# A change to a kernel

A Trainium2 kernel in raw Bass. Each change is traced through the code before it is run; then its result is given, and at the end why.

## The inputs

From the reference program:

~~~python
kernel_name = 'mk_cond_resid_d4_seqx_r4_e9dcd7'
~~~

The reference program's inputs, by name, type and shape:

~~~text
x: float32 [128, 64, 256]
itok_B_0_7: int32 [128]
condB_deltat: float32 [128]
itok_B_0_63: int32 [128]
L0_cond_weight: float32 [8, 256, 256]
L0_cond_bias: float32 [8, 256]
L1_cond_amplitudes: float32 [64]
L1_cond_frequencies: float32 [64]
L2_cond_W: float32 [64, 256, 256]
L2_cond_b: float32 [64, 256]
L3_cond_wi: float32 [1024, 256]
L3_cond_wo: float32 [256, 1024]
L3_cond_common_wi_a: float32 [16, 256]
L3_cond_common_wi_b: float32 [1024, 16]
L3_cond_common_wo_a: float32 [16, 1024]
L3_cond_common_wo_b: float32 [256, 16]
L3_cond_experts_wi_a: float32 [8, 16, 256]
L3_cond_experts_wi_b: float32 [8, 1024, 16]
L3_cond_experts_wo_a: float32 [8, 16, 1024]
L3_cond_experts_wo_b: float32 [8, 256, 16]
~~~

## The kernel

This version passes the check below. Parts that the changes do not touch are left out, as marked.

~~~python
from contextlib import ExitStack
import numpy as np
import concourse.bass as bass
from concourse import mybir
FP32 = mybir.dt.float32
F32R = mybir.dt.float32r
BF16 = mybir.dt.bfloat16
I32 = mybir.dt.int32
ALU = mybir.AluOpType
ACT = mybir.ActivationFunctionType
P = 128
BATCH, SEQ, D = 128, 64, 256
F = 1024
EXPERTS, RANK = 8, 16
CATEGORIES = 64
SPG = 4
GT = SPG * SEQ
GROUPS = BATCH // SPG
TILES = GT // P
HALVES = D // P
FT = F // P
PAIRS = FT // 2
PARTS = 3
PRODUCTS = [(2, 0), (0, 2), (1, 1), (1, 0), (0, 1), (0, 0)]
ALPHA = 2.0
def stack_constants():
    place = np.zeros((P, 2, PARTS, P), np.float32)
    for q, (w_part, a_part) in enumerate(PRODUCTS):
        for r in range(RANK):
            place[r::RANK, 0, a_part, RANK * q + r] = 1.0
            place[r::RANK, 1, w_part, RANK * q + r] = 1.0
    return place.reshape(P, 2, PARTS * P)
def small_constants():
    small = np.zeros((P, 1 + EXPERTS), np.float32)
    small[:, 0] = np.arange(P)
    for e in range(EXPERTS):
        small[RANK * e:RANK * (e + 1), 1 + e] = 1.0
    return small
def cond_resid_kernel(nc, x, experts, delta_t, cats, w0, b0, amplitudes, frequencies, w2, b2, wi, wo,
                      common_wi_a, common_wi_b, common_wo_a, common_wo_b,
                      experts_wi_a, experts_wi_b, experts_wo_a, experts_wo_b,
                      identity, place, small, out):
    x_rows = x.rearrange("b s d -> (b s) d").rearrange("(q t p) d -> q p t d", t=TILES, p=P)
    out_rows = out.rearrange("b s d -> (b s) d").rearrange("(q t p) d -> q p t d", t=TILES, p=P)
    rotation_dram = nc.dram_tensor("rotation_scratch", (2, BATCH * SEQ), FP32, kind="Internal").ap()
    ctx = ExitStack()
    with ctx:
        def sb(name, shape, dtype=FP32, stack=ctx):
            return stack.enter_context(nc.sbuf_tensor(name, shape, dtype))
        def sem(name):
            return ctx.enter_context(nc.semaphore(name))
        ident = sb("ident", [P, P])
        small_sb = sb("small_sb", [P, 1 + EXPERTS])
# ... lines 54 to 61 left out
        bias = sb("bias", [P, 2 * HALVES, BATCH])
        index_given = sb("index_given", [1, 2, BATCH], I32)
        index = sb("index", [1, 2, BATCH], I32)
# ... lines 65 to 68 left out
        scratch = ExitStack()
        wi_nat = sb("wi_nat", [P, FT, D], FP32, scratch)
        wo_nat = sb("wo_nat", [P, HALVES, F], FP32, scratch)
        w0_nat = sb("w0_nat", [P, EXPERTS, HALVES, D], FP32, scratch)
        ia_nat = sb("ia_nat", [P, D], FP32, scratch)
        ib_nat = sb("ib_nat", [P, FT, P], FP32, scratch)
        oa_nat = sb("oa_nat", [P, F], FP32, scratch)
        ob_nat = sb("ob_nat", [P, HALVES, P], FP32, scratch)
        cia = sb("cia", [RANK, D], FP32, scratch)
        cib_nat = sb("cib_nat", [P, FT, RANK], FP32, scratch)
        coa = sb("coa", [RANK, F], FP32, scratch)
        cob_nat = sb("cob_nat", [P, HALVES, RANK], FP32, scratch)
        cia2 = sb("cia2", [RANK, D], FP32, scratch)
        coa2 = sb("coa2", [RANK, F], FP32, scratch)
        cib_t = sb("cib_t", [RANK, F], FP32, scratch)
        cob_t = sb("cob_t", [RANK, D], FP32, scratch)
        rest = sb("rest", [P, 2, 512], FP32, scratch)
        b0_nat = sb("b0_nat", [EXPERTS, D], FP32, scratch)
        b2_nat = sb("b2_nat", [CATEGORIES, D], FP32, scratch)
        index_all = sb("index_all", [CATEGORIES, 2, BATCH], I32, scratch)
        index_f = sb("index_f", [CATEGORIES, 2, BATCH], FP32, scratch)
        one_hot = sb("one_hot", [CATEGORIES, 2, BATCH], FP32, scratch)
        rot = sb("rot", [P, 14, SEQ], FP32, scratch)
        dt_sb = sb("dt_sb", [P, 1], FP32, scratch)
        place_sb = sb("place_sb", [P, 2, PARTS * P], FP32, scratch)
        put = sb("put", [P, EXPERTS, PARTS * P], BF16, scratch)
        ib_parts = sb("ib_parts", [P, PARTS, F], BF16, scratch)
        ob_parts = sb("ob_parts", [P, PARTS, D], BF16, scratch)
        scratch.close()
        w0_stage = sb("w0_stage", [P, SPG, PARTS, HALVES * D], BF16)
        w2_parts = sb("w2_parts", [P, SPG, PARTS, HALVES * D], BF16)
# ... lines 100 to 119 left out
        banks = [ctx.enter_context(nc.psum_tensor(f"bank{n}", [P, 512], FP32)) for n in range(8)]
        def halves(bank):
            return bank[:, :].rearrange("p (h t) -> p h t", h=HALVES)
# ... lines 123 to 129 left out
        in_index = sem("in_index")
        index_ready = sem("index_ready")
# ... lines 132 to 136 left out
        in_wi = sem("in_wi")
        in_wo = sem("in_wo")
        in_bias = sem("in_bias")
        in_place = sem("in_place")
# ... lines 141 to 151 left out
        pre_high = sem("pre_high")
        pre_rest = sem("pre_rest")
        pre_mid = sem("pre_mid")
        pre_low = sem("pre_low")
# ... lines 156 to 167 left out
        stack1_full = sem("stack1_full")
# ... lines 169 to 191 left out
        stack1_done = sem("stack1_done")
# ... lines 193 to 200 left out
        w2_split = [sem(f"w2_split{s}") for s in range(SPG)]
        w0_staged = sem("w0_staged")
        ib_staged = sem("ib_staged")
        ob_staged = sem("ob_staged")
        pick_staged = sem("pick_staged")
        SPLIT2, SPLIT3, COPY = "two float32r parts", "three bfloat16 parts", "a copy"
        JOBS = []
        W0, WI, WO = ([(how, name, n) for n in range(count)] for how, name, count in
                      ((SPLIT3, "w0", EXPERTS), (SPLIT2, "wi", 4), (SPLIT2, "wo", FT // 2)))
        JOBS += W0[0:2] + [(COPY, "cib", 0), (COPY, "cib", 1), (COPY, "cob", 0)]
        JOBS += [WI[0], W0[2], WI[1], W0[3], WI[2], (SPLIT2, "ia", 0), WI[3], W0[4], WO[0], W0[5]]
        JOBS += [(SPLIT2, "oa", 0), WO[1], W0[6], (SPLIT2, "oa", 1), WO[2], W0[7]]
        JOBS += [(SPLIT3, "ib", 0), WO[3], (SPLIT3, "ib", 1), (COPY, "bias", 0), (SPLIT3, "ob", 0)]
        def job(name, n=0):
            return [i for i, (_, *which) in enumerate(JOBS) if which == [name, n]][0]
        THREES = [j for j in range(len(JOBS)) if JOBS[j][0] == SPLIT3]
        RESTS = [sum(JOBS[i][0] != COPY for i in range(j + 1)) for j in range(len(JOBS))]
        MID_LAG, LOW_LAG = 1, 2
        def job_views(j):
            how, name, n = JOBS[j]
            bank = banks[j % 8]
            if name == "w0":
                return bank[:, :], [w0_parts[:, n, q, :] for q in range(PARTS)]
            if name == "ia":
                return bank[:, 0:256].rearrange("p (h e) -> p h e", h=HALVES), (ia_hi[:], ia_lo[:])
            if name == "oa":
                t = slice(4 * n, 4 * n + 4)
                return bank[:, :].rearrange("p (k e) -> p k e", k=4), (oa_hi[:, t, :], oa_lo[:, t, :])
            if name == "ib":
                return bank[:, :], [ib_parts[:, q, 512 * n:512 * (n + 1)] for q in range(PARTS)]
            if name == "ob":
                return bank[:, 0:D], [ob_parts[:, q, :] for q in range(PARTS)]
            if name == "cib":
                return bank[0:RANK, :], (cib_t[:, 512 * n:512 * (n + 1)],)
            if name == "cob":
                return bank[0:RANK, 0:D], (cob_t[:, :],)
            if name == "bias":
                return bank[:, :].rearrange("p (h b) -> p h b", h=2 * HALVES), (bias[:],)
            if name == "wi":
                k, c = n // 2, slice(512 * (n % 2), 512 * (n % 2) + 512)
                return bank[:, :], (wi_hi[:, k, c], wi_lo[:, k, c])
            if name == "wo":
                t = slice(2 * n, 2 * n + 2)
                return bank[:, :].rearrange("p (k d) -> p k d", k=2), (wo_hi[:, t, :], wo_lo[:, t, :])
        SP, SCALAR, VECTOR = mybir.EngineType.SP, mybir.EngineType.Activation, mybir.EngineType.DVE
        def job_rest(j):
            columns = D if JOBS[j][1] == "ob" else 512
            return rest[:, THREES.index(j) % 2, 0:columns]
        def stack_banks(e):
            return banks[2 + 2 * (e % 2)], banks[3 + 2 * (e % 2)], banks[6 + e % 2]
        def group_indices(engine, which, q):
            _, values = nc.values_load_multi_w_load_instructions(
                index[0:1, which, bass.ds(SPG * q, SPG)], engines=(engine,), min_val=0,
                max_val=(EXPERTS, CATEGORIES)[which] - 1,
                skip_runtime_bounds_check_because="VectorE clamped the indices to this range")
            return values
        block = ctx.enter_context(nc.Block())
        @block.sync
        def _(sp):
            def load_w0(e):
                sp.dma_start(w0_nat[:, e], w0[e].rearrange("(h p) d -> p h d", p=P)).then_inc(in_w0[e], 16)
            def load_lora_b(e):
                columns = slice(RANK * e, RANK * (e + 1))
                sp.dma_start(ib_nat[:, :, columns],
                             experts_wi_b[e].rearrange("(t p) r -> p t r", p=P)).then_inc(in_lora_b, 16)
                sp.dma_start(ob_nat[:, :, columns],
                             experts_wo_b[e].rearrange("(t p) r -> p t r", p=P)).then_inc(in_lora_b, 16)
            sp.dma_start(ident[:], identity).then_inc(in_ident, 16)
            for e in range(4):
                load_w0(e)
            sp.dma_start(dt_sb[:], delta_t.rearrange("(b o) -> b o", o=1)).then_inc(in_rot, 16)
            sp.dma_start(rot[:, 0, :], amplitudes.partition_broadcast(P)).then_inc(in_rot, 16)
            sp.dma_start(rot[:, 1, :], frequencies.partition_broadcast(P)).then_inc(in_rot, 16)
            sp.dma_start(ia_nat[:], experts_wi_a.rearrange("e r d -> (e r) d")).then_inc(in_ia, 16)
            sp.dma_start(oa_nat[:], experts_wo_a.rearrange("e r f -> (e r) f")).then_inc(in_oa, 16)
            for e in range(4, EXPERTS):
                load_w0(e)
            sp.dma_start(index_given[:, 0, :], experts.rearrange("(o b) -> o b", o=1)).then_inc(in_index, 16)
            sp.dma_start(index_given[:, 1, :], cats.rearrange("(o b) -> o b", o=1)).then_inc(in_index, 16)
            for e in range(EXPERTS):
                load_lora_b(e)
            sp.dma_start(x_sb[:], x_rows[0]).then_inc(x_in, 16)
            def load_w2(q, s, category):
                sp.dma_start(w2_raw[:, s, :].rearrange("p (h d) -> p h d", h=HALVES),
                             w2[bass.ds(category, 1)].rearrange("o (h p) d -> p (o h) d", p=P)
                             ).then_inc(w2_in[s], 16)
            def load_rotation(q):
                sp.dma_start(rotation[:], rotation_dram[:, bass.ds(GT * q, GT)].partition_broadcast(P)
                             ).then_inc(rotation_in, 16)
            sp.wait_ge(index_ready, 1)
            categories = group_indices(SP, 1, 0)
            for s in range(SPG):
                load_w2(0, s, categories[s])
            sp.wait_ge(rot_trig, 1)
            sp.dma_start(rotation_dram[0].rearrange("(b s) -> b s", s=SEQ), rot[:, 12, :]).then_inc(rot_saved, 16)
            sp.dma_start(rotation_dram[1].rearrange("(b s) -> b s", s=SEQ), rot[:, 13, :]).then_inc(rot_saved, 16)
            sp.wait_ge(rot_saved, 32)
            load_rotation(0)
            def load_x(q):
                sp.wait_ge(x_turned, q)
                sp.dma_start(x_sb[:], x_rows[bass.ds(q, 1)].rearrange("o p t d -> p (o t) d")).then_inc(x_in, 16)
            def load_categories(q):
                categories = group_indices(SP, 1, q)
                for s in range(SPG):
                    sp.wait_ge(w2_split[s], q)
                    load_w2(q, s, categories[s])
            def load_factors(q):
                sp.wait_ge(y0_sin_done, q)
                load_rotation(q)
            def store(g):
                sp.wait_ge(out_taken, g + 2)
                sp.dma_start(out_rows[bass.ds(g, 1)].rearrange("o p t d -> p (o t) d"), out_sb[:]
                             ).then_inc(out_stored, 16)
# ... lines 314 to 324 left out
            for g in range(GROUPS - 3, GROUPS):
                store(g)
            sp.wait_ge(out_stored, 16 * (GROUPS + 1))
        @block.gpsimd
        def _(pool):
            steps = [0]
            def then(instruction):
                steps[0] += 1
                instruction.then_inc(rot_step, 1)
                pool.wait_ge(rot_step, steps[0])
            TWO_PI = 2.0 * np.pi
            ROUND = 1.5 * 2.0 ** 23
# ... lines 337 to 339 left out
            LIMIT = 3.1415925
# ... lines 341 to 343 left out
            for at, offset, shift in ((4, 0.0, 0.0), (5, 0.25, 0.5 * np.pi)):
                angle = 8 if at == 4 else 9
                then(nc.gpsimd.tensor_scalar(rot[:, at, :], rot[:, 3, :], float(1.0 / TWO_PI), offset, ALU.mult, ALU.add))
                then(nc.gpsimd.tensor_scalar(rot[:, 6, :], rot[:, at, :], ROUND, None, ALU.add))
                then(nc.gpsimd.tensor_scalar(rot[:, 7, :], rot[:, 6, :], -ROUND, None, ALU.add))
                before = rot[:, 3, :]
                for piece, to in ((C1, at), (C2, at), (C3, at)):
                    then(nc.gpsimd.tensor_scalar(rot[:, 6, :], rot[:, 7, :], -piece, None, ALU.mult))
                    then(nc.gpsimd.tensor_tensor(rot[:, to, :], rot[:, 6, :], before, ALU.add))
                    before = rot[:, to, :]
                then(nc.gpsimd.tensor_scalar(rot[:, 6, :], rot[:, at, :], shift, LIMIT, ALU.add, ALU.min))
                last = nc.gpsimd.tensor_scalar(rot[:, angle, :], rot[:, 6, :], -LIMIT, None, ALU.max)
                if at == 4:
                    then(last)
            last.then_inc(rot_angles, 1)
            pool.wait_ge(in_place, 32)
            for e in range(EXPERTS):
                nc.gpsimd.tensor_scalar(put[:, e, :], place_sb[:, 1, :], small_sb[:, 1 + e:2 + e], None, ALU.mult)
                last = nc.gpsimd.tensor_scalar(pick[:, e, :], place_sb[:, 0, :], small_sb[:, 1 + e:2 + e], ALPHA, ALU.mult, ALU.mult)
            last.then_inc(pick_done, 1)
            pool.wait_ge(rot_sines, 1)
            then(nc.gpsimd.tensor_tensor(rot[:, 4, :], rot[:, 2, :], rot[:, 11, :], ALU.mult))
            nc.gpsimd.tensor_scalar(rot[:, 12, :], rot[:, 4, :], 1.0, None, ALU.add)
            nc.gpsimd.tensor_tensor(rot[:, 13, :], rot[:, 2, :], rot[:, 10, :], ALU.mult).then_inc(rot_trig, 1)
            def w2_take_high(q):
                for s in range(SPG):
                    pool.wait_ge(w2_high[s], q + 1)
                    nc.gpsimd.tensor_tensor(w2_raw[:, s, :], w2_raw[:, s, :], w2_parts[:, s, 0, :],
                                            ALU.subtract).then_inc(w2_rested[s], 1)
            def w2_take_mid(q):
                for s in range(SPG):
                    pool.wait_ge(w2_mid[s], q + 1)
                    nc.gpsimd.tensor_tensor(w2_parts[:, s, 2, :], w2_raw[:, s, :], w2_parts[:, s, 1, :],
                                            ALU.subtract).then_inc(w2_split[s], 1)
            def add_bias2(q):
# ... lines 379 to 383 left out
            w2_take_high(0)
            w2_take_mid(0)
            add_bias2(0)
            w2_take_high(1)
            w2_take_mid(1)
            add_bias2(1)
            with pool.Fori(0, GROUPS - 2) as g:
                w2_take_high(g + 2)
                w2_take_mid(g + 2)
                add_bias2(g + 2)
        @block.scalar
        def _(act):
            act.dma_start(cib_nat[:], common_wi_b.rearrange("(t p) r -> p t r", p=P)).then_inc(in_common, 16)
            act.dma_start(cob_nat[:], common_wo_b.rearrange("(t p) r -> p t r", p=P)).then_inc(in_common, 16)
            act.dma_start(cia[:], common_wi_a).then_inc(in_common, 16)
            act.dma_start(coa[:], common_wo_a).then_inc(in_common, 16)
            act.dma_start(wi_nat[:], wi.rearrange("(t p) d -> p t d", p=P)).then_inc(in_wi, 16)
            act.dma_start(small_sb[:], small).then_inc(in_place, 16)
            act.dma_start(place_sb[:], place).then_inc(in_place, 16)
            act.dma_start(wo_nat[:], wo.rearrange("(t p) f -> p t f", p=P)).then_inc(in_wo, 16)
            act.dma_start(index_all[:, 0, :], experts.partition_broadcast(CATEGORIES)).then_inc(in_bias, 16)
            act.dma_start(index_all[:, 1, :], cats.partition_broadcast(CATEGORIES)).then_inc(in_bias, 16)
            act.dma_start(b0_nat[:], b0).then_inc(in_bias, 16)
            act.dma_start(b2_nat[:], b2).then_inc(in_bias, 16)
            for j, (how, name, n) in enumerate(JOBS):
                if name == "wi" and n == 0:
                    act.wait_ge(in_common, 64)
                    nc.scalar.mul(cia2[:], cia[:], ALPHA)
                    nc.scalar.mul(coa2[:], coa[:], ALPHA).then_inc(common_scaled, 1)
                bank, parts = job_views(j)
                act.wait_ge(pre_full, j + 1)
                nc.scalar.copy(parts[0], bank).then_inc(pre_high, 1)
                if name == "wo" and n == 1:
                    act.wait_ge(rot_angles, 1)
                    nc.scalar.activation(rot[:, 10, :], rot[:, 8, :], ACT.Sin)
                    nc.scalar.activation(rot[:, 11, :], rot[:, 9, :], ACT.Sin).then_inc(rot_sines, 1)
                for i in THREES:
                    if i + MID_LAG == j or (j == len(JOBS) - 1 and i + MID_LAG > j):
                        act.wait_ge(pre_rest, RESTS[i])
                        nc.scalar.copy(job_views(i)[1][1], job_rest(i)).then_inc(pre_mid, 1)
            def expert_stacks(e):
                act.wait_ge(exp_full, e + 1)
                nc.scalar.copy(ib_stack[:, e, 0:512], stack_banks(e)[0][:, :])
                nc.scalar.copy(ob_stack[:, e, :], stack_banks(e)[2][:, 0:D]).then_inc(exp_act, 1)
            def x_take_high(q):
                act.wait_ge(x_turned, q + 1)
                nc.scalar.copy(x_parts[:, 0], halves(turn_bank)).then_inc(x_high, 1)
            def x_take_mid(q):
                act.wait_ge(x_rested, q + 1)
                nc.scalar.copy(x_parts[:, 1], x_rest[:]).then_inc(x_mid, 1)
            def y1_take_high(q):
                act.wait_ge(y1_done, q + 1)
                nc.scalar.copy(y1_parts[:, 0], y1[:]).then_inc(y1_high, 1)
            def y1_take_mid(q):
                act.wait_ge(y1_rested, q + 1)
                nc.scalar.copy(y1_parts[:, 1], y1_rest[:]).then_inc(y1_mid, 1)
            def y2_take_high(q):
                act.wait_ge(y2_done, q + 1)
                nc.scalar.copy(y2_hi[:], y2[:, bass.ds(q % 2, 1)].rearrange("p o h t -> p (o h) t")
                               ).then_inc(y2_high, 1)
            def low_take_high(q, full, high):
                act.wait_ge(full, q + 1)
                nc.scalar.copy(low_parts[:, 0], low_bank).then_inc(high, 1)
            def low_take_mid(q, rested, mid):
                act.wait_ge(rested, q + 1)
                nc.scalar.copy(low_parts[:, 1], low_rest[:]).then_inc(mid, 1)
            def take_stack(q, full, done):
                act.wait_ge(full, q + 1)
                nc.scalar.copy(stack[:], stack_bank).then_inc(done, 1)
            def hidden_take_high(g, k):
                act.wait_ge(hidden_full[k], g + 1)
                nc.scalar.activation(hid_hi[:, 2 * k:2 * k + 2, :], halves(hidden_banks[k]), ACT.Relu
                                     ).then_inc(hid_high[k], 1)
            def w2_take_high(q, samples=range(SPG)):
                for s in samples:
                    act.wait_ge(w2_in[s], 16 * q + 16)
                    nc.scalar.copy(w2_parts[:, s, 0, :], w2_raw[:, s, :]).then_inc(w2_high[s], 1)
            def w2_take_mid(q):
                for s in range(SPG):
                    act.wait_ge(w2_rested[s], q + 1)
                    nc.scalar.copy(w2_parts[:, s, 1, :], w2_raw[:, s, :]).then_inc(w2_mid[s], 1)
            def take_out(g):
                act.wait_ge(out_turned, g + 1)
                act.wait_ge(out_stored, 16 * g + 16)
                nc.scalar.copy(out_sb[:], turn_bank[:, :].rearrange("p (t d) -> p t d", t=TILES)
                               ).then_inc(out_taken, 1)
            def stage_ib(q):
                experts_of = group_indices(SCALAR, 0, q)
                for s in range(SPG):
                    last = nc.scalar.copy(ib_stage[:, s, :],
                                          ib_stack[:, bass.ds(experts_of[s], 1), :].rearrange("p o c -> p (o c)"))
                last.then_inc(ib_staged, 1)
            def body(g, middle, front):
                n, m = g + 1, g + 2
                if front:
                    x_take_high(m)
                hidden_take_high(g, 0)
                hidden_take_high(g, 1)
                if front:
                    x_take_mid(m)
                hidden_take_high(g, 2)
                hidden_take_high(g, 3)
                if middle:
                    stage_ib(n)
                    y2_take_high(n)
                low_take_high(g, low2_full, low2_high)
                if front:
                    w2_take_high(n + 1, [0])
                low_take_mid(g, low2_rested, low2_mid)
                if front:
                    w2_take_high(n + 1, [1, 2, 3])
                take_stack(g, stack2_full, stack2_done)
                if front:
                    w2_take_mid(n + 1)
                    y1_take_high(m)
                if middle:
                    low_take_high(n, low1_full, low1_high)
                    low_take_mid(n, low1_rested, low1_mid)
                if front:
                    y1_take_mid(m)
                take_out(g)
                if middle:
                    take_stack(n, stack1_full, stack1_done)
            act.wait_ge(pre_full, len(JOBS))
            act.wait_ge(pre_rest, RESTS[-1])
            act.wait_ge(pre_low, len(THREES))
            act.wait_ge(index_ready, 1)
            act.sem_inc(out_taken, 1)
            act.sem_inc(out_stored, 16)
            w2_take_high(0, [0, 1])
            x_take_high(0)
            w2_take_high(0, [2, 3])
            x_take_mid(0)
            expert_stacks(0)
            w2_take_mid(0)
            expert_stacks(1)
            expert_stacks(2)
            expert_stacks(3)
            y1_take_high(0)
            x_take_high(1)
            y1_take_mid(0)
            x_take_mid(1)
            expert_stacks(4)
            expert_stacks(5)
            y2_take_high(0)
            expert_stacks(6)
            w2_take_high(1, [0, 1])
            expert_stacks(7)
            w2_take_high(1, [2, 3])
            act.wait_ge(rot_saved, 32)
            act.wait_ge(exp_full, EXPERTS)
            act.wait_ge(exp_dve, EXPERTS)
            act.wait_ge(exp_act, EXPERTS)
            act.wait_ge(pick_done, 1)
            low_take_high(0, low1_full, low1_high)
            low_take_mid(0, low1_rested, low1_mid)
            w2_take_mid(1)
            y1_take_high(1)
            y1_take_mid(1)
            take_stack(0, stack1_full, stack1_done)
            stage_ib(0)
            with act.Fori(0, GROUPS - 2) as g:
                body(g, True, True)
            body(GROUPS - 2, True, False)
            body(GROUPS - 1, False, False)
        @block.vector
        def _(dve):
            def index_work():
                dve.wait_ge(in_index, 32)
                nc.vector.tensor_scalar(index[:, 0, :], index_given[:, 0, :], 0, EXPERTS - 1, ALU.max, ALU.min)
                nc.vector.tensor_scalar(index[:, 1, :], index_given[:, 1, :], 0, CATEGORIES - 1, ALU.max, ALU.min
                                        ).then_inc(index_ready, 1)
                dve.wait_ge(in_bias, 64)
                dve.wait_ge(in_place, 32)
                nc.vector.tensor_copy(index_f[:], index_all[:]).then_inc(hot_cast, 1)
                dve.wait_ge(hot_cast, 1)
                nc.vector.tensor_scalar(one_hot[:], index_f[:], small_sb[0:CATEGORIES, 0:1], None, ALU.is_equal
                                        ).then_inc(hot_done, 1)
            for j, (how, name, n) in enumerate(JOBS):
                if (name, n) == ("oa", 1):
                    index_work()
                if how != COPY:
                    bank, parts = job_views(j)
                    dve.wait_ge(pre_high, j + 1)
                if how == SPLIT2:
                    nc.vector.tensor_tensor(parts[1], bank, parts[0], ALU.subtract).then_inc(pre_rest, 1)
                if how == SPLIT3:
                    order = THREES.index(j)
                    if order >= 2:
                        dve.wait_ge(pre_low, order - 1)
                    nc.vector.tensor_tensor(job_rest(j), bank, parts[0], ALU.subtract).then_inc(pre_rest, 1)
                for i in THREES:
                    if i + LOW_LAG == j or (j == len(JOBS) - 1 and i + LOW_LAG > j):
                        dve.wait_ge(pre_mid, THREES.index(i) + 1)
                        parts = job_views(i)[1]
                        nc.vector.tensor_tensor(parts[2], job_rest(i), parts[1], ALU.subtract).then_inc(pre_low, 1)
            def expert_stacks(e):
                dve.wait_ge(exp_full, e + 1)
                nc.vector.tensor_copy(ib_stack[:, e, 512:1024], stack_banks(e)[1][:, :]).then_inc(exp_dve, 1)
            def stage_w0(experts_of):
                for s in range(SPG):
                    last = nc.vector.tensor_copy(w0_stage[:, s].rearrange("p k c -> p (k c)"),
                                                 w0_parts[:, bass.ds(experts_of[s], 1)].rearrange("p o k c -> p (o k c)"))
                last.then_inc(w0_staged, 1)
            def stage_ob(experts_of):
                for s in range(SPG):
                    last = nc.vector.tensor_copy(ob_stage[:, s, :],
                                                 ob_stack[:, bass.ds(experts_of[s], 1), :].rearrange("p o c -> p (o c)"))
                last.then_inc(ob_staged, 1)
            def stage_pick(experts_of):
                for s in range(SPG):
                    last = nc.vector.tensor_copy(pick_stage[:, s, :],
                                                 pick[:, bass.ds(experts_of[s], 1), :].rearrange("p o c -> p (o c)"))
                last.then_inc(pick_staged, 1)
            def x_take_rest(q):
                dve.wait_ge(x_high, q + 1)
                nc.vector.tensor_tensor(x_rest[:], halves(turn_bank), x_parts[:, 0], ALU.subtract).then_inc(x_rested, 1)
            def x_add_bias(q):
                b = bias[:, 0:HALVES, bass.ds(SPG * q, SPG)].unsqueeze(3)
                nc.vector.tensor_tensor(x_bias[:].rearrange("p h (s t) -> p h s t", s=SPG),
                                        turn_bank[:, :].rearrange("p (h s t) -> p h s t", h=HALVES, s=SPG),
                                        b.to_broadcast([P, HALVES, SPG, SEQ]), ALU.add).then_inc(x_biased, 1)
            def x_take_low(q):
                dve.wait_ge(x_mid, q + 1)
                nc.vector.tensor_tensor(x_parts[:, 2], x_rest[:], x_parts[:, 1], ALU.subtract).then_inc(x_split, 1)
            def hidden_take_low(g, k):
                dve.wait_ge(hid_high[k], g + 1)
# ... lines 611 to 613 left out
            def l0_sum(q):
                dve.wait_ge(l0_full, q + 1)
                dve.wait_ge(x_biased, q + 1)
                nc.vector.tensor_tensor(y0[:], halves(front_bank), x_bias[:], ALU.add).then_inc(y0_done, 1)
            def rotate(q):
                dve.wait_ge(rotation_in, 16 * q + 16)
                dve.wait_ge(y0_done, q + 1)
                nc.vector.tensor_tensor(y0_cos[:], y0[:], rotation[:, 0, :].unsqueeze(1).to_broadcast([P, HALVES, GT]),
                                        ALU.mult).then_inc(y0_cos_done, 1)
                nc.vector.tensor_tensor(y0_sin[:], y0[:], rotation[:, 1, :].unsqueeze(1).to_broadcast([P, HALVES, GT]),
                                        ALU.mult).then_inc(y0_sin_done, 1)
            def rotate_sum(q):
                dve.wait_ge(y0_cos_done, q + 1)
                dve.wait_ge(y0_sin_done, q + 1)
                nc.vector.tensor_tensor(y1[:, 0], y0_cos[:, 0], y0_sin[:, 1], ALU.subtract)
                nc.vector.tensor_tensor(y1[:, 1], y0_sin[:, 0], y0_cos[:, 1], ALU.add).then_inc(y1_done, 1)
            def y1_take_rest(q):
                dve.wait_ge(y1_high, q + 1)
                nc.vector.tensor_tensor(y1_rest[:], y1[:], y1_parts[:, 0], ALU.subtract).then_inc(y1_rested, 1)
            def y1_take_low(q):
                dve.wait_ge(y1_mid, q + 1)
                nc.vector.tensor_tensor(y1_parts[:, 2], y1_rest[:], y1_parts[:, 1], ALU.subtract).then_inc(y1_split, 1)
            def low_take_rest(q, high, rested):
                dve.wait_ge(high, q + 1)
                nc.vector.tensor_tensor(low_rest[:], low_bank, low_parts[:, 0], ALU.subtract).then_inc(rested, 1)
            def low_take_low(q, mid, split):
                dve.wait_ge(mid, q + 1)
                nc.vector.tensor_tensor(low_parts[:, 2], low_rest[:], low_parts[:, 1], ALU.subtract).then_inc(split, 1)
            def l2_sum(q):
                dve.wait_ge(l2_full, q + 1)
# ... lines 644 to 646 left out
            def y2_take_low(q):
                dve.wait_ge(y2_high, q + 1)
                nc.vector.tensor_tensor(y2_lo[:], y2[:, bass.ds(q % 2, 1)].rearrange("p o h t -> p (o h) t"),
                                        y2_hi[:], ALU.subtract).then_inc(y2_split, 1)
# ... lines 651 to 655 left out
            def body(g, middle, front):
                n, m = g + 1, g + 2
                if front:
                    x_take_rest(m)
                hidden_take_low(g, 0)
                hidden_take_low(g, 1)
                if front:
                    x_add_bias(m)
                    x_take_low(m)
                hidden_take_low(g, 2)
                hidden_take_low(g, 3)
                if front:
                    stage_w0(group_indices(VECTOR, 0, m))
                if middle:
                    experts_of = group_indices(VECTOR, 0, n)
                    l2_sum(n)
                    y2_take_low(n)
                low_take_rest(g, low2_high, low2_rested)
                low_take_low(g, low2_mid, low2_split)
                if front:
                    l0_sum(m)
                    rotate(m)
                if middle:
                    dve.wait_ge(stack2_full, g + 1)
                if front:
                    rotate_sum(m)
                elif middle:
                    dve.wait_ge(y2_split, n + 1)
                if middle:
                    stage_pick(experts_of)
                l3_sum(g)
                if front:
                    y1_take_rest(m)
                if middle:
                    low_take_rest(n, low1_high, low1_rested)
                    stage_ob(experts_of)
                    low_take_low(n, low1_mid, low1_split)
                if front:
                    y1_take_low(m)
            dve.wait_ge(pre_full, len(JOBS))
            dve.wait_ge(pre_high, len(JOBS))
            dve.wait_ge(pre_mid, len(THREES))
            dve.wait_ge(pre_rest, RESTS[-1])
            dve.wait_ge(pre_low, len(THREES))
            experts_of = group_indices(VECTOR, 0, 0)
            stage_w0(experts_of)
# ... lines 702 to 723 left out
            dve.wait_ge(rot_saved, 32)
            dve.wait_ge(exp_full, EXPERTS)
            dve.wait_ge(pick_done, 1)
            dve.wait_ge(exp_act, EXPERTS)
            dve.wait_ge(exp_dve, EXPERTS)
            low_take_rest(0, low1_high, low1_rested)
            stage_pick(experts_of)
# ... lines 731 to 742 left out
        def _(pe):
            pe.wait_ge(in_ident, 16)
            def free(j):
                if j >= 8:
                    pe.wait_ge(pre_high, j - 7)
                    pe.wait_ge(pre_rest, RESTS[j - 8])
            arrived = {
                "ia": (in_ia, 16), "oa": (in_oa, 16), "ib": (in_lora_b, 16 * 2 * EXPERTS), "cib": (in_common, 64),
                "wi": (in_wi, 16), "wo": (in_wo, 16), "bias": (in_bias, 64),
            }
            for j, (how, name, n) in enumerate(JOBS):
# ... lines 754 to 789 left out
                if name == "wi":
                    k, half = n // 2, n % 2
                    if n == 0:
                        pe.wait_ge(common_scaled, 1)
                        pe.wait_ge(pre_high, job("cob") + 1)
                    nc.tensor.matmul(bank[:, :], cia2[:, P * k:P * (k + 1)], cib_t[:, 512 * half:512 * half + 512],
                                     start=True, stop=True, skip_group_check=True)
                    for i in range(4):
                        last = nc.tensor.matmul(bank[:, P * i:P * (i + 1)], wi_nat[:, 4 * half + i, P * k:P * (k + 1)],
                                                ident[:], start=False, stop=True, skip_group_check=True)
                if name == "wo":
                    for i in range(2):
                        t = 2 * n + i
                        nc.tensor.matmul(bank[:, D * i:D * (i + 1)], coa2[:, P * t:P * (t + 1)], cob_t[:],
                                         start=True, stop=True, skip_group_check=True)
                        for h in range(HALVES):
                            last = nc.tensor.matmul(bank[:, D * i + P * h:D * i + P * (h + 1)],
                                                    wo_nat[:, h, P * t:P * (t + 1)], ident[:],
                                                    start=False, stop=True, skip_group_check=True)
                last.then_inc(pre_full, 1)
            pe.wait_ge(pre_high, len(JOBS))
            pe.wait_ge(pre_rest, RESTS[-1])
            pe.wait_ge(pre_mid, len(THREES))
            pe.wait_ge(pre_low, len(THREES))
            def expert_stacks(e):
                if e == 0:
                    pe.wait_ge(pick_done, 1)
                if e >= 2:
                    pe.wait_ge(exp_act, e - 1)
                    pe.wait_ge(exp_dve, e - 1)
                for bank, parts, columns in zip(stack_banks(e), (ib_parts, ib_parts, ob_parts),
                                                (slice(0, 512), slice(512, 1024), slice(0, D))):
                    for part in range(PARTS):
                        last = nc.tensor.matmul(bank[:, 0:columns.stop - columns.start],
                                                put[:, e, P * part:P * (part + 1)], parts[:, part, columns],
                                                start=(part == 0), stop=(part == PARTS - 1))
                last.then_inc(exp_full, 1)
            def turn_x(q):
                pe.wait_ge(x_in, 16 * q + 16)
                for t in range(TILES):
                    for h in range(HALVES):
                        last = nc.tensor.transpose(halves(turn_bank)[:, h, P * t:P * (t + 1)],
                                                   x_sb[:, t, P * h:P * (h + 1)], ident[:])
                last.then_inc(x_turned, 1)
# ... lines 834 to 846 left out
            def l0(q):
                pe.wait_ge(x_split, q + 1)
                pe.wait_ge(w0_staged, q + 1)
                per_sample(w0_stage, x_parts, l0_full)
            def l2(q):
                pe.wait_ge(y1_split, q + 1)
                for s in range(SPG):
                    pe.wait_ge(w2_split[s], q + 1)
                per_sample(w2_parts, y1_parts, l2_full)
            def three(bank, w_hi, w_lo, a_hi, a_lo, start=False, stop=False):
                nc.tensor.matmul(bank, w_lo, a_hi, start=start, stop=False, skip_group_check=True)
                nc.tensor.matmul(bank, w_hi, a_lo, start=False, stop=False, skip_group_check=True)
                return nc.tensor.matmul(bank, w_hi, a_hi, start=False, stop=stop, skip_group_check=True)
            def low1(q):
                pe.wait_ge(y2_split, q + 1)
                for k in range(HALVES):
                    last = three(low_bank, ia_hi[:, k, :], ia_lo[:, k, :], y2_hi[:, k, :], y2_lo[:, k, :],
                                 start=(k == 0), stop=(k == HALVES - 1))
                last.then_inc(low1_full, 1)
# ... lines 866 to 872 left out
            def pick_stack(q, split, full):
                pe.wait_ge(split, q + 1)
                for s in range(SPG):
                    for part in range(PARTS):
                        last = nc.tensor.matmul(stack_bank[:, SEQ * s:SEQ * (s + 1)],
                                                pick_stage[:, s, P * part:P * (part + 1)],
                                                low_parts[:, part, SEQ * s:SEQ * (s + 1)],
                                                start=(part == 0), stop=(part == PARTS - 1))
                last.then_inc(full, 1)
            def hidden_base(k):
                for i in range(2):
                    f = 2 * k + i
                    for h in range(HALVES):
                        three(halves(hidden_banks[k])[:, i, :], wi_hi[:, h, P * f:P * (f + 1)],
                              wi_lo[:, h, P * f:P * (f + 1)], y2_hi[:, h, :], y2_lo[:, h, :],
                              start=(i == 0 and h == 0), stop=(h == HALVES - 1))
# ... lines 889 to 896 left out
            def out_half(h):
                for k in range(FT):
                    three(halves(out_bank)[:, h, :], wo_hi[:, k, P * h:P * (h + 1)], wo_lo[:, k, P * h:P * (h + 1)],
                          hid_hi[:, k, :], hid_lo[:, k, :], start=(h == 0 and k == 0), stop=(k == FT - 1))
# ... lines 901 to 917 left out
            def body(g, middle, front):
                n, m = g + 1, g + 2
                if front:
                    pe.wait_ge(out_taken, g + 1)
                    turn_x(m)
                hidden_base(2)
                pe.wait_ge(stack1_done, g + 1)
                pe.wait_ge(ib_staged, g + 1)
                hidden_lora(0)
                hidden_lora(1)
                hidden_base(3)
                hidden_lora(2)
                hidden_lora(3)
                if middle:
                    l2(n)
                low2(g)
                out_half(0)
                pick_stack(g, low2_split, stack2_full)
                if front:
                    pe.wait_ge(y2_done, n + 1)
                    l0(m)
                out_half(1)
                if middle:
                    pe.wait_ge(stack2_done, g + 1)
                    low1(n)
                out_lora(g)
                if middle:
                    hidden_base(0)
                turn_out(g, m if front else GROUPS - 1)
                if middle:
                    hidden_base(1)
                    pe.wait_ge(pick_staged, n + 1)
                    pick_stack(n, low1_split, stack1_full)
            turn_x(0)
            expert_stacks(0)
            l0(0)
            pe.wait_ge(x_biased, 1)
            turn_x(1)
            for e in range(1, 6):
                expert_stacks(e)
            l2(0)
            expert_stacks(6)
            pe.wait_ge(y2_done, 1)
            l0(1)
            expert_stacks(7)
            pe.wait_ge(exp_act, EXPERTS)
            pe.wait_ge(exp_dve, EXPERTS)
            low1(0)
            hidden_base(0)
            pe.wait_ge(pick_staged, 1)
            pick_stack(0, low1_split, stack1_full)
            hidden_base(1)
            with pe.Fori(0, GROUPS - 2) as g:
                body(g, True, True)
            body(GROUPS - 2, True, False)
            body(GROUPS - 1, False, False)
_INS = ['x', 'itok_B_0_7', 'condB_deltat', 'itok_B_0_63', 'L0_cond_weight', 'L0_cond_bias',
# ... lines 975 to 977 left out
_OUT = ((BATCH, SEQ, D), 'float32')
def kernel(**inputs):
# ... lines 980 to 987 left out
    for name, a in given.items():
        arrays[f"in_{name}_dram"] = a
        args.append(nc.dram_tensor(f"in_{name}_dram", a.shape, mybir.dt.from_np(a.dtype), kind="ExternalInput").ap())
    args.append(nc.dram_tensor("out_0_dram", _OUT[0], FP32, kind="ExternalOutput").ap())
# ... lines 992 to 995 left out
~~~

## The check

Each version is built for the chip and then run in the instruction-level simulator with its race detector on. The run must end, and the outputs must be finite and agree with the reference within bounds. A version can fail by a data race, a semaphore race, a deadlock, NaN or inf, wrong values, a read of memory that it has not written, or a refusal by the build. The simulator fills memory that was never written with NaN and refuses most reads of bytes that still belong to an earlier tile.

## Change 1, to the kernel above

~~~diff
--- before.py
+++ after.py
@@ -23,6 +23,7 @@
 PARTS = 3
 PRODUCTS = [(2, 0), (0, 2), (1, 1), (1, 0), (0, 1), (0, 0)]
 ALPHA = 2.0
+REST_PLACES = 3
 def stack_constants():
     place = np.zeros((P, 2, PARTS, P), np.float32)
     for q, (w_part, a_part) in enumerate(PRODUCTS):
@@ -82,7 +83,7 @@
         coa2 = sb("coa2", [RANK, F], FP32, scratch)
         cib_t = sb("cib_t", [RANK, F], FP32, scratch)
         cob_t = sb("cob_t", [RANK, D], FP32, scratch)
-        rest = sb("rest", [P, 2, 512], FP32, scratch)
+        rest = sb("rest", [P, REST_PLACES, 512], FP32, scratch)
         b0_nat = sb("b0_nat", [EXPERTS, D], FP32, scratch)
         b2_nat = sb("b2_nat", [CATEGORIES, D], FP32, scratch)
         index_all = sb("index_all", [CATEGORIES, 2, BATCH], I32, scratch)
@@ -207,10 +208,10 @@
         JOBS = []
         W0, WI, WO = ([(how, name, n) for n in range(count)] for how, name, count in
                       ((SPLIT3, "w0", EXPERTS), (SPLIT2, "wi", 4), (SPLIT2, "wo", FT // 2)))
-        JOBS += W0[0:2] + [(COPY, "cib", 0), (COPY, "cib", 1), (COPY, "cob", 0)]
-        JOBS += [WI[0], W0[2], WI[1], W0[3], WI[2], (SPLIT2, "ia", 0), WI[3], W0[4], WO[0], W0[5]]
-        JOBS += [(SPLIT2, "oa", 0), WO[1], W0[6], (SPLIT2, "oa", 1), WO[2], W0[7]]
-        JOBS += [(SPLIT3, "ib", 0), WO[3], (SPLIT3, "ib", 1), (COPY, "bias", 0), (SPLIT3, "ob", 0)]
+        JOBS += [W0[0], (COPY, "cib", 0), W0[1], (COPY, "cib", 1), (COPY, "cob", 0)]
+        JOBS += [WI[0], W0[2], WI[1], WI[2], W0[3], WI[3], WO[0], W0[4], WO[1], W0[5], (SPLIT2, "ia", 0)]
+        JOBS += [(SPLIT2, "oa", 0), WO[2], W0[6], (SPLIT2, "oa", 1), W0[7]]
+        JOBS += [(SPLIT3, "ib", 0), (SPLIT3, "ib", 1), (SPLIT3, "ob", 0), (COPY, "bias", 0), WO[3]]
         def job(name, n=0):
             return [i for i, (_, *which) in enumerate(JOBS) if which == [name, n]][0]
         THREES = [j for j in range(len(JOBS)) if JOBS[j][0] == SPLIT3]
@@ -245,7 +246,7 @@
         SP, SCALAR, VECTOR = mybir.EngineType.SP, mybir.EngineType.Activation, mybir.EngineType.DVE
         def job_rest(j):
             columns = D if JOBS[j][1] == "ob" else 512
-            return rest[:, THREES.index(j) % 2, 0:columns]
+            return rest[:, THREES.index(j) % REST_PLACES, 0:columns]
         def stack_banks(e):
             return banks[2 + 2 * (e % 2)], banks[3 + 2 * (e % 2)], banks[6 + e % 2]
         def group_indices(engine, which, q):
@@ -266,17 +267,24 @@
                 sp.dma_start(ob_nat[:, :, columns],
                              experts_wo_b[e].rearrange("(t p) r -> p t r", p=P)).then_inc(in_lora_b, 16)
             sp.dma_start(ident[:], identity).then_inc(in_ident, 16)
-            for e in range(4):
-                load_w0(e)
+            load_w0(0)
+            sp.dma_start(index_given[:, 0, :], experts.rearrange("(o b) -> o b", o=1)).then_inc(in_index, 16)
+            sp.dma_start(index_given[:, 1, :], cats.rearrange("(o b) -> o b", o=1)).then_inc(in_index, 16)
+            load_w0(1)
+            sp.dma_start(wi_nat[:], wi.rearrange("(t p) d -> p t d", p=P)).then_inc(in_wi, 16)
             sp.dma_start(dt_sb[:], delta_t.rearrange("(b o) -> b o", o=1)).then_inc(in_rot, 16)
             sp.dma_start(rot[:, 0, :], amplitudes.partition_broadcast(P)).then_inc(in_rot, 16)
             sp.dma_start(rot[:, 1, :], frequencies.partition_broadcast(P)).then_inc(in_rot, 16)
+            load_w0(2)
+            load_w0(3)
+            sp.dma_start(wo_nat[:], wo.rearrange("(t p) f -> p t f", p=P)).then_inc(in_wo, 16)
+            sp.dma_start(small_sb[:], small).then_inc(in_place, 16)
+            load_w0(4)
+            load_w0(5)
             sp.dma_start(ia_nat[:], experts_wi_a.rearrange("e r d -> (e r) d")).then_inc(in_ia, 16)
             sp.dma_start(oa_nat[:], experts_wo_a.rearrange("e r f -> (e r) f")).then_inc(in_oa, 16)
-            for e in range(4, EXPERTS):
-                load_w0(e)
-            sp.dma_start(index_given[:, 0, :], experts.rearrange("(o b) -> o b", o=1)).then_inc(in_index, 16)
-            sp.dma_start(index_given[:, 1, :], cats.rearrange("(o b) -> o b", o=1)).then_inc(in_index, 16)
+            load_w0(6)
+            load_w0(7)
             for e in range(EXPERTS):
                 load_lora_b(e)
             sp.dma_start(x_sb[:], x_rows[0]).then_inc(x_in, 16)
@@ -358,7 +366,7 @@
             last.then_inc(rot_angles, 1)
             pool.wait_ge(in_place, 32)
             for e in range(EXPERTS):
-                nc.gpsimd.tensor_scalar(put[:, e, :], place_sb[:, 1, :], small_sb[:, 1 + e:2 + e], None, ALU.mult)
+                nc.gpsimd.tensor_scalar(put[:, e, :], place_sb[:, 1, :], small_sb[:, 1 + e:2 + e], 1.0, ALU.mult, ALU.mult)
                 last = nc.gpsimd.tensor_scalar(pick[:, e, :], place_sb[:, 0, :], small_sb[:, 1 + e:2 + e], ALPHA, ALU.mult, ALU.mult)
             last.then_inc(pick_done, 1)
             pool.wait_ge(rot_sines, 1)
@@ -397,14 +405,12 @@
             act.dma_start(cob_nat[:], common_wo_b.rearrange("(t p) r -> p t r", p=P)).then_inc(in_common, 16)
             act.dma_start(cia[:], common_wi_a).then_inc(in_common, 16)
             act.dma_start(coa[:], common_wo_a).then_inc(in_common, 16)
-            act.dma_start(wi_nat[:], wi.rearrange("(t p) d -> p t d", p=P)).then_inc(in_wi, 16)
-            act.dma_start(small_sb[:], small).then_inc(in_place, 16)
-            act.dma_start(place_sb[:], place).then_inc(in_place, 16)
-            act.dma_start(wo_nat[:], wo.rearrange("(t p) f -> p t f", p=P)).then_inc(in_wo, 16)
-            act.dma_start(index_all[:, 0, :], experts.partition_broadcast(CATEGORIES)).then_inc(in_bias, 16)
-            act.dma_start(index_all[:, 1, :], cats.partition_broadcast(CATEGORIES)).then_inc(in_bias, 16)
-            act.dma_start(b0_nat[:], b0).then_inc(in_bias, 16)
-            act.dma_start(b2_nat[:], b2).then_inc(in_bias, 16)
+            def load_bias_and_place():
+                act.dma_start(place_sb[:], place).then_inc(in_place, 16)
+                act.dma_start(index_all[:, 0, :], experts.partition_broadcast(CATEGORIES)).then_inc(in_bias, 16)
+                act.dma_start(index_all[:, 1, :], cats.partition_broadcast(CATEGORIES)).then_inc(in_bias, 16)
+                act.dma_start(b0_nat[:], b0).then_inc(in_bias, 16)
+                act.dma_start(b2_nat[:], b2).then_inc(in_bias, 16)
             for j, (how, name, n) in enumerate(JOBS):
                 if name == "wi" and n == 0:
                     act.wait_ge(in_common, 64)
@@ -413,7 +419,9 @@
                 bank, parts = job_views(j)
                 act.wait_ge(pre_full, j + 1)
                 nc.scalar.copy(parts[0], bank).then_inc(pre_high, 1)
-                if name == "wo" and n == 1:
+                if name == "wi" and n == 1:
+                    load_bias_and_place()
+                if name == "w0" and n == 6:
                     act.wait_ge(rot_angles, 1)
                     nc.scalar.activation(rot[:, 10, :], rot[:, 8, :], ACT.Sin)
                     nc.scalar.activation(rot[:, 11, :], rot[:, 9, :], ACT.Sin).then_inc(rot_sines, 1)
@@ -458,8 +466,8 @@
                 for s in samples:
                     act.wait_ge(w2_in[s], 16 * q + 16)
                     nc.scalar.copy(w2_parts[:, s, 0, :], w2_raw[:, s, :]).then_inc(w2_high[s], 1)
-            def w2_take_mid(q):
-                for s in range(SPG):
+            def w2_take_mid(q, samples=range(SPG)):
+                for s in samples:
                     act.wait_ge(w2_rested[s], q + 1)
                     nc.scalar.copy(w2_parts[:, s, 1, :], w2_raw[:, s, :]).then_inc(w2_mid[s], 1)
             def take_out(g):
@@ -526,10 +534,11 @@
             expert_stacks(4)
             expert_stacks(5)
             y2_take_high(0)
+            w2_take_high(1)
             expert_stacks(6)
-            w2_take_high(1, [0, 1])
+            w2_take_mid(1, [0, 1])
             expert_stacks(7)
-            w2_take_high(1, [2, 3])
+            w2_take_mid(1, [2, 3])
             act.wait_ge(rot_saved, 32)
             act.wait_ge(exp_full, EXPERTS)
             act.wait_ge(exp_dve, EXPERTS)
@@ -537,22 +546,21 @@
             act.wait_ge(pick_done, 1)
             low_take_high(0, low1_full, low1_high)
             low_take_mid(0, low1_rested, low1_mid)
-            w2_take_mid(1)
+            stage_ib(0)
+            take_stack(0, stack1_full, stack1_done)
             y1_take_high(1)
             y1_take_mid(1)
-            take_stack(0, stack1_full, stack1_done)
-            stage_ib(0)
             with act.Fori(0, GROUPS - 2) as g:
                 body(g, True, True)
             body(GROUPS - 2, True, False)
             body(GROUPS - 1, False, False)
         @block.vector
         def _(dve):
-            def index_work():
-                dve.wait_ge(in_index, 32)
-                nc.vector.tensor_scalar(index[:, 0, :], index_given[:, 0, :], 0, EXPERTS - 1, ALU.max, ALU.min)
-                nc.vector.tensor_scalar(index[:, 1, :], index_given[:, 1, :], 0, CATEGORIES - 1, ALU.max, ALU.min
-                                        ).then_inc(index_ready, 1)
+            dve.wait_ge(in_index, 32)
+            nc.vector.tensor_scalar(index[:, 0, :], index_given[:, 0, :], 0, EXPERTS - 1, ALU.max, ALU.min)
+            nc.vector.tensor_scalar(index[:, 1, :], index_given[:, 1, :], 0, CATEGORIES - 1, ALU.max, ALU.min
+                                    ).then_inc(index_ready, 1)
+            def index_rows():
                 dve.wait_ge(in_bias, 64)
                 dve.wait_ge(in_place, 32)
                 nc.vector.tensor_copy(index_f[:], index_all[:]).then_inc(hot_cast, 1)
@@ -561,7 +569,7 @@
                                         ).then_inc(hot_done, 1)
             for j, (how, name, n) in enumerate(JOBS):
                 if (name, n) == ("oa", 1):
-                    index_work()
+                    index_rows()
                 if how != COPY:
                     bank, parts = job_views(j)
                     dve.wait_ge(pre_high, j + 1)
@@ -569,8 +577,8 @@
                     nc.vector.tensor_tensor(parts[1], bank, parts[0], ALU.subtract).then_inc(pre_rest, 1)
                 if how == SPLIT3:
                     order = THREES.index(j)
-                    if order >= 2:
-                        dve.wait_ge(pre_low, order - 1)
+                    if order >= REST_PLACES:
+                        dve.wait_ge(pre_low, order - REST_PLACES + 1)
                     nc.vector.tensor_tensor(job_rest(j), bank, parts[0], ALU.subtract).then_inc(pre_rest, 1)
                 for i in THREES:
                     if i + LOW_LAG == j or (j == len(JOBS) - 1 and i + LOW_LAG > j):
@@ -807,13 +815,12 @@
                                                     wo_nat[:, h, P * t:P * (t + 1)], ident[:],
                                                     start=False, stop=True, skip_group_check=True)
                 last.then_inc(pre_full, 1)
-            pe.wait_ge(pre_high, len(JOBS))
-            pe.wait_ge(pre_rest, RESTS[-1])
-            pe.wait_ge(pre_mid, len(THREES))
-            pe.wait_ge(pre_low, len(THREES))
             def expert_stacks(e):
                 if e == 0:
                     pe.wait_ge(pick_done, 1)
+                    pe.wait_ge(pre_high, job("ob") + 1)
+                    pe.wait_ge(pre_mid, len(THREES))
+                    pe.wait_ge(pre_low, len(THREES))
                 if e >= 2:
                     pe.wait_ge(exp_act, e - 1)
                     pe.wait_ge(exp_dve, e - 1)
@@ -948,18 +955,21 @@
                     hidden_base(1)
                     pe.wait_ge(pick_staged, n + 1)
                     pick_stack(n, low1_split, stack1_full)
+            pe.wait_ge(pre_high, len(JOBS))
+            pe.wait_ge(pre_rest, RESTS[-1])
             turn_x(0)
             expert_stacks(0)
+            expert_stacks(1)
             l0(0)
             pe.wait_ge(x_biased, 1)
             turn_x(1)
-            for e in range(1, 6):
+            for e in range(2, 6):
                 expert_stacks(e)
             l2(0)
             expert_stacks(6)
+            expert_stacks(7)
             pe.wait_ge(y2_done, 1)
             l0(1)
-            expert_stacks(7)
             pe.wait_ge(exp_act, EXPERTS)
             pe.wait_ge(exp_dve, EXPERTS)
             low1(0)
~~~

### Trace

1. The hunks in order:
- `REST_PLACES = 3`, with `rest` grown from 4096 to 6144 bytes per partition.
- `JOBS` reordered, which changes `banks[j % 8]`, `THREES` and `RESTS`.
- `job_rest` cycles modulo 3.
- SP now loads `wi_nat`, `wo_nat` and `small_sb`, and loads the index rows early.
- Pool `put` gets a second multiply by 1.0.
- ACT issues `place_sb` and the bias loads after job wi 1, and the sines after w0 6.
- ACT `w2_take_mid` takes samples. `w2_take_high(1)`, `w2_take_mid(1)`, `stage_ib(0)` and `take_stack(0)` move.
- DVE clamps the indices first. `index_rows` stays at oa 1.
- The DVE wait on `pre_low` is recomputed.
- PE moves its pre waits, and issues stacks 1 and 7 earlier.

2. `JOBS` by number: 0 w0_0, 1 cib0, 2 w0_1, 3 cib1, 4 cob, 5 wi0, 6 w0_2, 7 wi1, 8 wi2, 9 w0_3, 10 wi3, 11 wo0, 12 w0_4, 13 wo1, 14 w0_5, 15 ia, 16 oa0, 17 wo2, 18 w0_6, 19 oa1, 20 w0_7, 21 ib0, 22 ib1, 23 ob, 24 bias, 25 wo3. That is 26 jobs with none lost. `THREES` = 0, 2, 6, 9, 12, 14, 18, 20, 21, 22, 23, eleven entries.

3. Bank reuse: job 8 needs `pre_high` ≥ 1 and `pre_rest` ≥ RESTS[0] = 1. Job 9 reuses the bank of cib0 and needs `pre_high` ≥ 2, with RESTS[1] = 1. Job 25 reuses bank 1 from job 17 and needs `pre_high` ≥ 18 and RESTS[17]. Both readers of every old bank are covered.

4. Could a slot of `rest` be overwritten while in use? Order 3 (job 9) waits `pre_low` ≥ 1. Order 7 (job 20) waits ≥ 5, and order 10 (job 23) waits ≥ 8. Each low subtraction waits `pre_mid`, so both readers of the slot are finished.
Could DVE wait on its own later instruction? Order 7 is job 20, whose low is issued at job 22, before 23. Order 6 (job 18) is issued at 20, before job 22 needs ≥ 7. Order 5 (job 14) is issued at 16, before 21. No self-wait arises.

5. End of the lag clauses: job 23's mid is issued at 24 and its low at 25. The `j == len(JOBS) - 1` arms add nothing. Eleven increments of each meet `len(THREES)`.

6. Operand dependencies: `pe.wait_ge(pre_high, job("cob") + 1)` is 5, and cib0, cib1 and cob are jobs 1, 3 and 4, all before wi0. ACT scales `cia2` and `coa2` at job 5 ahead of its `pre_full` wait, so `common_scaled` cannot block. wo0 at 11 comes later. Each name's n = 0 precedes its higher n. The waits using `arrived` lie in unseen lines 754 to 789.

7. Loads: `in_wi` and `in_wo` still get 16. `in_place` gets 16 from SP and 16 from ACT, and every wait is for 32, the full total. A partial sum cannot meet it; this respects the Trainium skill's DMA page, where only the full count proves that data landed. `in_index` totals 32 and `in_bias` 64.

8. Can the delayed ACT loads deadlock? They follow the copy of job 7. Before that ACT needs `pre_full` 1 to 8, `in_common`, and `pre_rest` 1 and 2 from DVE; PE needs the `ident`, w0, wi and common loads, and `common_scaled` and `pre_high` 5 from ACT. DVE opens on `in_index`, which SP issues unconditionally. `index_rows` at job 19 waits `in_place` 32, with `small_sb` issued by SP before any SP wait. Pool's wait on `in_place` follows `rot_angles`, so ACT's wait at job 18 does not depend on job order. No cycle.

9. `index_ready` now fires at the start, so SP may write `w2_raw` much earlier. Does `w2_raw` overlie scratch? Its declaration is unseen. In the passing order `index_ready` already preceded the w0_7, wo2, ib and ob jobs. Directly after `w2_parts` it would occupy offsets 24576 to 32768, which is `w0_nat` for experts 4 to 7, still awaited by w0_7, so the old code would already race there. Of the four hidden lines after `index`, one can hold it. The evidence points outside scratch, though no printed line proves it.

10. Growth of `rest` shifts later scratch buffers up 2048 bytes. Offsets before: `rest` at about 59008, `rot` at 68224, `place_sb` 71812, `put` 74884, `ib_parts` 81028, end 88708. Buffers written before the stack waits (`w0_stage`, `w2_parts`, x, y0, y1, y2 sets) sum to about 53 KB, if they are declared first. The upward shift takes the late scratch farther from them. The others on ACT and DVE follow the waits on `rot_saved`, `exp_full` and `pick_done`. Peak, from shapes inferred for the unseen persistents, is about 115236 + 90756 = 205992 bytes, under about 208 KiB.

11. Pool: `tensor_scalar(..., 1.0, ALU.mult, ALU.mult)` has the same form as `pick` beside it, and a value times 1.0 is unchanged. All operands are in SBUF.

12. Group 1 of w2: ACT `w2_take_high(1)` overwrites part 0 after `y2_take_high(0)`, which waits `y2_done` 1. DVE's `l2_sum` begins with `dve.wait_ge(l2_full, q + 1)`, so l2(0) has read `w2_parts`. `w2_take_mid(1)` waits `w2_rested[s]` ≥ 2, which Pool gives after `add_bias2(0)`. That body is partly unseen, but the bias of group 0 plausibly precedes `y2_done`. Reloading `w2_raw` waits `w2_split[s]` ≥ 1. PE by then can run stack 6 and stack 7 without new ACT work, since `exp_act` reaches 6 before `y2_take_high(0)`.

13. PE: stack 1 uses banks 4, 5, 7, and all pre banks are free through `pre_high` 26 and `RESTS[-1]`, now waited before `turn_x(0)`. `pre_mid` and `pre_low` sit in `expert_stacks(0)`, before `ib_parts` is read. Stack 7 before l0(1) needs `exp_dve` ≥ 6. If DVE copied stack 5 only after `l0_sum(1)` this would block; lines 702 to 723 are unseen. ACT copies stack 5 before y2, and PE places stack 5 before l2(0), so a DVE copy that late would be odd.

14. ACT `take_stack(0)` now precedes `y1_take_high(1)`. It waits `stack1_full` 1, which needs `pick_staged` 1 (stage_pick follows `low_take_rest(0)` directly) and `low1_split` 1. A cycle would need DVE to issue `y1_take_rest(1)` before `low_take_low(0)`, in unseen lines 731 to 742. ACT's old order gave the low parts first, so the natural DVE order has `low_take_low(0)` first. Open, but not shown. `stack` itself has no earlier reader.

15. `stage_ib(0)` follows `exp_act` and `exp_dve` waits and ACT's `index_ready` wait. DVE reads `index` far later, after the waits on `hot_cast`, set by a later DVE instruction, so the clamp is complete.

16. No printed line shows a fault. The riskiest new access is ACT's early `w2_parts` write for group 1, closed by the `y2_done` wait behind `l2_full`. The residual risk is the order of unseen DVE lines against the moved `take_stack(0)` and stack 7. The forecast is a pass.

Verdict before the run: it passes the check (chance of passing: 82 in 100).

### Result

The version passed the check.

## Why change 1 passed

A near version deadlocked:

~~~text
DeadlockException: Deadlock detected!
simulate(): machine quiescent with 23 timeline(s) still parked — deadlock:
  core 0 I-124: parked on SemWait { wait: SyncWait { sync_type: semaphore, id: 144, ant_name: Some("x_turned"), wait_mode: sem_ge_imm, wait_value: Some(1), wait_reg: None }, receive_overhead_ns: 0 }
  core 0 I-1593: parked on SemWait { wait: SyncWait { sync_type: semaphore, id: 130, ant_name: Some("pre_high"), wait_mode: sem_ge_imm, wait_value: Some(26), wait_reg: None }, receive_overhead_ns: 12 }
[cut]
~~~

From that version to this one:

~~~diff
--- before.py
+++ after.py
@@ -24,4 +24,5 @@
 PRODUCTS = [(2, 0), (0, 2), (1, 1), (1, 0), (0, 1), (0, 0)]
 ALPHA = 2.0
+REST_PLACES = 3
 def stack_constants():
     place = np.zeros((P, 2, PARTS, P), np.float32)
@@ -83,5 +84,5 @@
         cib_t = sb("cib_t", [RANK, F], FP32, scratch)
         cob_t = sb("cob_t", [RANK, D], FP32, scratch)
-        rest = sb("rest", [P, 2, 512], FP32, scratch)
+        rest = sb("rest", [P, REST_PLACES, 512], FP32, scratch)
         b0_nat = sb("b0_nat", [EXPERTS, D], FP32, scratch)
         b2_nat = sb("b2_nat", [CATEGORIES, D], FP32, scratch)
@@ -246,5 +247,5 @@
         def job_rest(j):
             columns = D if JOBS[j][1] == "ob" else 512
-            return rest[:, THREES.index(j) % 2, 0:columns]
+            return rest[:, THREES.index(j) % REST_PLACES, 0:columns]
         def stack_banks(e):
             return banks[2 + 2 * (e % 2)], banks[3 + 2 * (e % 2)], banks[6 + e % 2]
@@ -577,6 +578,6 @@
                 if how == SPLIT3:
                     order = THREES.index(j)
-                    if order >= 2:
-                        dve.wait_ge(pre_low, order - 1)
+                    if order >= REST_PLACES:
+                        dve.wait_ge(pre_low, order - REST_PLACES + 1)
                     nc.vector.tensor_tensor(job_rest(j), bank, parts[0], ALU.subtract).then_inc(pre_rest, 1)
                 for i in THREES:
~~~

DVE could most easily have broken by waiting on a `pre_low` increment that it issues itself later. In iteration `j`, the wait before writing `job_rest(j)` comes ahead of the `LOW_LAG` loop, which issues the low of job `j - 2`.

The new `JOBS` puts w0_7, ib0, ib1 and ob at 20, 21, 22 and 23, orders 7 to 10. With two places, order 9 waits for `pre_low` ≥ 8. The eighth increment is job 20's low, issued later in that same iteration 22, so only seven exist. That self-wait comes from the code.

With `REST_PLACES = 3`, `dve.wait_ge(pre_low, order - REST_PLACES + 1)` asks 7 for order 9, met at iteration 20. It asks 8 for order 10, met at iteration 22.

The near version's message fits. ACT copies job 23 (`pre_high` 24), then parks on `RESTS[22]` for ib1's mid. PE can finish all jobs, so it likely is I-1593, at `pre_high` 26, while I-124 waits for `x_turned` 1. The printed part of the message does not name the DVE wait.

Two places were safe in the original kernel because wo3 stood between ib0 and ib1. Order 9 was job 23, and job 20's low was issued at 22.

On a chip. No chip run of this version is shown, and a pass in the simulator leaves that open.

The trace in hindsight. The forecast was right. Step 4 decided it: it recounted the three-place waits and tested DVE against its own later increments for orders 8, 9 and 10 (jobs 21, 22 and 23); for order 7 it gave only the wait value. Step 16 ranked the early `w2_parts` write as riskiest, whereas the near run puts the tight spot in `rest`. Steps 9, 10, 12, 13 and 14 leaned on left-out lines: the place of `w2_raw`, the inferred totals, the `y2_done` increment, and the DVE order around stacks and low parts. The pass settles for the simulator that stack 7 and the moved `take_stack(0)` do not deadlock, that the build finds space, and that no race was reported on `w2_raw` or `w2_parts`.

To carry over. When a job list is reordered around a small ring buffer whose release the waiting engine issues itself, check for each job that the release its wait asks for is issued earlier on that engine, counting the lag and the position of the wait within the iteration.
